# A change to a kernel

A Trainium2 kernel in Tile. Each change is traced through the code before it is run; then its result is given, and at the end why.

## The inputs

From the reference program:

~~~python
kernel_name = 'mk_recurrent_d2_jaxref_r4_4890a3'
~~~

The reference program's inputs, by name, type and shape:

~~~text
L0_attn_x: float32 [4, 1024, 512]
L0_attn_Wqkv: float32 [512, 1536]
L0_attn_bqkv: float32 [1536]
L0_attn_Wout: float32 [512, 512]
L0_attn_bout: float32 [512]
L0_attn_slopes: float32 [16]
L0_ffn_w_fc: float32 [2048, 512]
L0_ffn_w_proj: float32 [512, 2048]
L1_attn_wq: float32 [512, 512]
L1_attn_wk: float32 [512, 512]
L1_attn_wv: float32 [512, 512]
L1_attn_wo: float32 [512, 512]
L1_ffn_wq_gate: int32 [1408, 512]
L1_ffn_s_gate: float32 [1408]
L1_ffn_wq_up: int32 [1408, 512]
L1_ffn_s_up: float32 [1408]
L1_ffn_wq_down: int32 [512, 1408]
L1_ffn_s_down: float32 [512]
~~~

## The kernel

This version passes the check below. Parts that the changes do not touch are left out, as marked.

~~~python
import math
from collections import deque
from contextlib import ExitStack
import numpy as np
import concourse.bass as bass
import concourse.tile as tile
from concourse import mybir
from concourse.masks import make_identity
from concourse._compat import with_exitstack
F32 = mybir.dt.float32
F32R = mybir.dt.float32r
I32 = mybir.dt.int32
AF = mybir.ActivationFunctionType
ALU = mybir.AluOpType
AX = mybir.AxisListType
P = 128
B, N, D = 4, 1024, 512
NT = B * N
H, HD = 16, 32
KD = D // P
NTILE = NT // P
BLK = 512
TPB = BLK // P
NBLK = NT // BLK
# ... lines 25 to 27 left out
QEPS = 1e-6
@with_exitstack
def kernel_body(ctx, tc, ins, out):
    nc = tc.nc
    PSUM = bass.MemoryType.PSUM
    const = ctx.enter_context(tc.tile_pool(name="const", bufs=1))
    dram = ctx.enter_context(tc.tile_pool(name="dram", bufs=1, space=bass.MemoryType.DRAM))
# ... lines 35 to 37 left out
    def big(name):
        return psum.tile([P, 2, 512], F32, tag="big", name=name)
    def acc(name):
        return psum.tile([P, 512], F32, tag="acc", name=name)
    def tr(name):
        return psum.tile([P, 4, P], F32, tag="tr", name=name)
    x1 = dram.tile([NT, D], F32, tag="x1", name="x1")
    x1_t = x1.rearrange("(t p) d -> t p d", p=P)
    s0 = dram.tile([NT, D], F32, tag="s0", name="s0")
    s0_t = s0.rearrange("(t p) d -> t p d", p=P)
    ident = const.tile([P, P], F32, tag="ident", name="ident")
    make_identity(nc, ident)
    ones = const.tile([P, P], F32, tag="ones", name="ones")
    nc.vector.memset(ones, 1.0)
    eps5 = const.tile([P, 1], F32, tag="eps5", name="eps5")
    nc.vector.memset(eps5, 1e-5)
    eps6 = const.tile([P, 1], F32, tag="eps6", name="eps6")
    nc.vector.memset(eps6, 1e-6)
    less128 = const.tile([P, 1], F32, tag="less128", name="less128")
    nc.vector.memset(less128, -128.0)
    onesr = const.tile([P, P], F32R, tag="onesr", name="onesr")
    nc.vector.tensor_copy(onesr, ones)
    xpool = ctx.enter_context(tc.tile_pool(name="xn", bufs=2, reuse_waits="tile"))
    def xpair(name):
        return [xpool.tile([P, KD, BLK], F32, tag=f"xp{n}", name=f"{name}_{n}") for n in range(2)]
    es1 = ExitStack()
    w0 = es1.enter_context(tc.tile_pool(name="w0", bufs=1, reuse_waits="tile"))
    shared = ("wk", "wq", "wv", "wo")
    def shared_tile(tag, name):
        return w0.tile([P, KD, D], F32, tag=tag, name=name)
    layer0 = ctx.enter_context(ExitStack())
    st0 = [const.tile([P, TPB, 4], F32, tag=f"st0_{i}", name=f"st0_{i}") for i in range(NBLK)]
    st1 = const.tile([P, NTILE, 2], F32, tag="st1", name="st1")
    shift = const.tile([P, NTILE], F32, tag="shift", name="shift")
    one_i = const.tile([P, TPB], I32, tag="one_i", name="one_i")
    nc.vector.memset(one_i, 1)
    xnT_d = [dram.tile([KD, P, N], F32, tag=f"xnT{b}", name=f"xnT_d{b}") for b in range(B)]
    xp0_d = [
        [dram.tile([KD, P, BLK], F32, tag=f"xp0_{i}_{m}", name=f"xp0_d{i}_{m}") for m in range(2)]
        for i in range(NBLK)
    ]
    more_d = dram.tile([NBLK, BLK], F32, tag="more", name="more_d")
    def moments(pool, src, dst, name, pinned=False):
        n = src.shape[1] // 512
        bs = pool.tile([P, n, 6], F32, tag=f"bs{n}", name=f"bs_{name}")
        for c in range(n):
            seen = nc.vector.bn_stats(bs[:, c, :], src[:, c * 512 : (c + 1) * 512])
            if pinned:
                tc.keep_in_program_order(seen)
        nc.vector.bn_aggr(dst, bs.rearrange("p c s -> p (c s)"))
    def inv_std(v, eps):
        nc.scalar.activation(v, v, AF.Sqrt, bias=eps)
        nc.vector.reciprocal(v, v)
    def root(v, eps, pool, name, pinned=False):
        n = v.shape[1]
        w = pool.tile([P, 3, n], F32, tag="rw", name=f"rw_{name}")
        bits = pool.tile([P, n], I32, tag="rb", name=f"rb_{name}")
# ... lines 95 to 107 left out
    def norm1(blk, pool):
        ts = slice(blk * TPB, (blk + 1) * TPB)
        root(st1[:, ts, 1], 1e-5, pool, f"n{blk}", True)
        nc.vector.scalar_tensor_tensor(
            shift[:, ts], st1[:, ts, 0], -1.0, st1[:, ts, 1], ALU.mult, ALU.mult
        )
    def transpose_to(dst, src, name, on_scalar):
        t = tr(f"tr_{name}")
        for k in range(4):
            nc.tensor.transpose(t[:, k, :], src[:, k * P : (k + 1) * P], ident)
        if on_scalar:
            nc.scalar.copy(dst, t)
        else:
            nc.vector.tensor_copy(dst, t)
    NH0 = FF0 // P
    f0w = layer0.enter_context(tc.tile_pool(name="f0w", bufs=1, reuse_waits="tile"))
    f0s = layer0.enter_context(tc.tile_pool(name="f0s", bufs=2, reuse_waits="tile"))
# ... lines 125 to 129 left out
    wpj = [f0w.tile([P, D], F32R, tag=f"wpj{c}", name=f"wpj{c}") for c in range(wpj0)]
# ... lines 131 to 137 left out
    gam = {n: f0w.tile([P, 4], F32, tag=f"gam_{n}", name=f"gam_{n}") for n in chunks}
    part0 = {n: f0w.tile([P, NH0], F32, tag=f"part_{n}", name=f"part_{n}") for n in chunks}
    def raw0(n, c, use):
        w = f0s.tile([P, D], F32, tag="raw", name=f"raw_{n}{c}_{use}")
        tc.keep_in_program_order(nc.sync.dma_start(out=w, in_=chunks[n][c]))
        return w
    def magnitude(n, c, w):
        tc.keep_in_program_order(
            nc.vector.tensor_reduce(
                part0[n][:, c : c + 1], w, AX.X, ALU.add, apply_absolute_value=True
            )
        )
    def thresholds(n):
        tot = tr(f"tot_{n}")[:, 0, :]
        nc.tensor.matmul(tot[:, :NH0], lhsT=ones, rhs=part0[n], start=True, stop=True)
        g = gam[n]
        nc.vector.tensor_reduce(g[:, 0:1], tot[:, :NH0], AX.X, ALU.add)
        nc.vector.tensor_scalar(g[:, 0:1], g[:, 0:1], 1.0 / (FF0 * D), None, ALU.mult)
        nc.vector.tensor_scalar(g[:, 1:2], g[:, 0:1], QEPS, 0.5, ALU.add, ALU.mult)
        nc.vector.tensor_scalar(g[:, 2:3], g[:, 1:2], -1.0, None, ALU.mult)
        nc.vector.tensor_scalar(g[:, 3:4], g[:, 0:1], 0.5, None, ALU.mult)
    def ternary(n, c, w):
        if n == "fc":
            k, j = divmod(c, FF0 // D)
            dst = wfc[k][:, j * D : (j + 1) * D]
        else:
            dst = wpj[c]
        neg = f0s.tile([P, D], F32, tag="neg", name=f"neg_{n}{c}", bufs=1)
        tc.keep_in_program_order(
            nc.vector.tensor_scalar(neg, w, gam[n][:, 2:3], None, ALU.is_lt)
        )
        nc.vector.scalar_tensor_tensor(dst, w, gam[n][:, 1:2], neg, ALU.is_gt, ALU.subtract)
    def weights0():
        jobs = [(magnitude, n, c) for n in chunks for c in range(NH0)]
        jobs += [(ternary, "fc", c) for c in range(NH0)] + [(ternary, "pj", c) for c in range(wpj0)]
        w = raw0(*jobs[0][1:], 0)
        for m, (job, n, c) in enumerate(jobs):
            nxt = raw0(*jobs[m + 1][1:], m + 1) if m + 1 < len(jobs) else None
            if m == 2 * NH0:
                for each in chunks:
                    thresholds(each)
            job(n, c, w)
            w = nxt
            yield
    xparts = {}
    def ffn_in(blk):
        xparts[blk] = xpair(f"xp_{blk}")
        for m in range(2):
            tc.keep_in_program_order(
                nc.sync.dma_start(out=xparts[blk][m], in_=xp0_d[blk][m].rearrange("k p n -> p k n"))
            )
    with ExitStack() as es:
        psum = es.enter_context(
            tc.tile_pool(name="psum0", bufs=2, space=PSUM, reuse_waits="tile")
        )
        wp = es.enter_context(tc.tile_pool(name="a0w", bufs=1, reuse_waits="tile"))
        p2 = es.enter_context(tc.tile_pool(name="a0", bufs=2, reuse_waits="tile"))
        xt = {}
        def load_x(blk):
            for i in range(TPB):
                t = blk * TPB + i
                xt[t] = p2.tile([P, D], F32, tag="x", name=f"x0_{t}", bufs=4)
                nc.sync.dma_start(out=xt[t], in_=x_t[t])
# ... lines 201 to 204 left out
        held = [w.rearrange("p k n -> p (k n)") for j in range(2) for w in xpair(f"wqkv{j}")]
        wqkv = [w[:, : 3 * D] for w in held]
        bqk = wp.tile([P, 8], F32, tag="bqk", name="bqk")
# ... lines 208 to 215 left out
        slb = wp.tile([P, H], F32, tag="slb", name="slb")
        nc.sync.dma_start(out=slb, in_=ins["slopes"].partition_broadcast(P))
        slp = wp.tile([P, 4], F32, tag="slp", name="slp")
        nc.sync.dma_start(out=slp, in_=ins["slopes_p"])
        bdmask = wp.tile([P, P], F32, tag="bdmask", name="bdmask")
        nc.sync.dma_start(out=bdmask, in_=ins["c_bdmask"])
        kj = wp.tile([P, 1], F32, tag="kj", name="kj")
# ... lines 223 to 225 left out
        wout = wp.tile([P, KD, D], F32, tag="wout", name="wout")
        nc.sync.dma_start(out=wout, in_=ins["Wout"].rearrange("(k p) n -> p k n", p=P))
        dec = wp.tile([P, H, P], F32, tag="dec", name="dec")
        qdec = held[0][:, 3 * D :].rearrange("p (g i) -> p g i", i=P)
        kdec = wp.tile([P, H], F32, tag="kdec", name="kdec")
        blkdec = wp.tile([P, 4], F32, tag="blkdec", name="blkdec")
        state = [wp.tile([P, TPB + 1, P], F32, tag=f"st{g}", name=f"state{g}") for g in range(4)]
        xnTs, vs, oTs = {}, {}, {}
        mores = {}
        def moments0(blk):
            st = st0[blk]
            for i in range(TPB):
                t = blk * TPB + i
                moments(p2, xt[t], st[:, i, 0:2], f"a{t}", True)
            nc.vector.tensor_copy(st[:, :, 2], st[:, :, 1])
            inv_std(st[:, :, 1], eps5)
            xnTs[blk] = p2.tile([P, KD, BLK], F32, tag="xnT", name=f"xnT0_{blk}")
            norms0(blk)
        def norms0(blk):
            st = st0[blk]
            nc.vector.tensor_tensor(st[:, :, 3], st[:, :, 1], st[:, :, 1], ALU.mult)
            nc.vector.tensor_tensor(st[:, :, 3], st[:, :, 3], st[:, :, 2], ALU.mult)
            inv_std(st[:, :, 3], eps6)
            nc.gpsimd.dma_start(out=more_d[blk].rearrange("(i p) -> p i", p=P), in_=st[:, :, 3])
        def scale(blk):
            more = mores[blk] = p2.tile([P, BLK], F32, tag="s", name=f"more_{blk}")
            tc.keep_in_program_order(
                nc.sync.dma_start(out=more, in_=more_d[blk].partition_broadcast(P))
            )
            for k in range(KD):
                x = xnTs[blk][:, k, :]
                tc.keep_in_program_order(nc.gpsimd.tensor_tensor(x, x, more, ALU.mult))
        def split(blk, k):
            x = xnTs[blk][:, k, :]
            hi = p2.tile([P, BLK], F32, tag="xn", name=f"hi_{blk}_{k}")
            tc.keep_in_program_order(nc.scalar.copy(hi.bitcast(F32R), x))
            tc.keep_in_program_order(
                nc.vector.tensor_tensor(x.bitcast(F32R), x, hi, ALU.subtract)
            )
            for m, part in enumerate((hi, x)):
                tc.keep_in_program_order(nc.gpsimd.dma_start(out=xp0_d[blk][m][k], in_=part))
        def turn0(blk, i):
            st = st0[blk]
            t = blk * TPB + i
            xn = p2.tile([P, D], F32, tag="xn", name=f"xn0_{t}")
            nc.vector.tensor_scalar(
                xn, xt.pop(t), st[:, i, 0:1], st[:, i, 1:2], ALU.subtract, ALU.mult
            )
            transpose_to(xnTs[blk][:, :, i * P : (i + 1) * P], xn, f"x0_{t}", True)
        def values(blk, i):
            if i == 0:
                vs[blk] = p2.tile([P, TPB, D], F32, tag="v", name=f"v0_{blk}")
            a = acc(f"v0ps_{blk}_{i}")
            for k in range(KD):
                nc.tensor.matmul(
                    a, lhsT=xnTs[blk][:, k, i * P : (i + 1) * P], rhs=wqkv[k][:, 2 * D : 3 * D],
                    start=(k == 0), stop=(k == KD - 1),
                )
            nc.vector.tensor_tensor(vs[blk][:, i, :], a, vb, ALU.add)
        def output(blk, i):
            a = acc(f"wo0_{blk}_{i}")
            for g in range(4):
                nc.tensor.matmul(
                    a, lhsT=oTs[blk, g][:, i * P : (i + 1) * P], rhs=wout[:, g, :],
                    start=(g == 0), stop=(g == 3),
                )
            s = p2.tile([P, D], F32, tag="s", name=f"s0_{blk}_{i}")
            nc.vector.tensor_tensor(s, a, boutb, ALU.add)
            nc.sync.dma_start(out=s0_t[blk * TPB + i], in_=s)
        def project(blk, g):
            nm = f"{blk}_{g}"
            qT = p2.tile([P, BLK], F32, tag="qT", name=f"qT0_{nm}")
            kT = p2.tile([P, BLK], F32, tag="kT", name=f"kT0_{nm}")
# ... lines 299 to 308 left out
            qd = p2.tile([P, TPB, P], F32, tag="qd", name=f"qd0_{nm}")
# ... lines 310 to 314 left out
        def used(blk):
            return TPB if blk % 2 == 0 else TPB - 1
        def turn_k(blk, g, kT):
# ... lines 318 to 322 left out
            kd = p2.tile([P, TPB, P], F32, tag="kd", name=f"kd0_{nm}", bufs=1)
# ... lines 324 to 353 left out
        def scores(blk, g, qT, kT):
# ... lines 355 to 365 left out
            for pair in range(2):
                pt = p2.tile([P, 2, TPB, P], F32, tag="pt", name=f"pt0_{nm}_{pair}", bufs=3)
# ... lines 368 to 375 left out
        def outs(blk, g, qd, pts):
# ... lines 377 to 394 left out
            oTs[blk, g] = p2.tile([P, BLK], F32, tag="oT", name=f"oT0_{nm}", bufs=6)
# ... lines 396 to 398 left out
        xnTs[0] = p2.tile([P, KD, BLK], F32, tag="xnT", name="xnT0_0")
        for i in range(TPB + 1):
            if i < TPB:
                bs = p2.tile([P, 1, 6], F32, tag="bs1", name=f"bs_a{i}")
# ... lines 403 to 414 left out
        with tc.tile_pool(name="decw", bufs=1) as dp:
            cst = dp.tile([P, 3, P], F32, tag="cst", name="cst")
# ... lines 417 to 472 left out
    with ExitStack() as es:
        pp = es.enter_context(
            tc.tile_pool(name="psumf0", bufs=1, space=PSUM, reuse_waits="tile")
        )
        p2 = es.enter_context(tc.tile_pool(name="f0", bufs=2, reuse_waits="tile"))
        def tr0(name):
            return pp.tile([P, KD, P], F32, tag="tr", name=name)
        hparts, sums, mvs, x1s, xnTp = {}, {}, {}, {}, {}
        for c in range(wpj0, NH0):
            wpj.append(p2.tile([P, D], F32R, tag=f"wpj{c}", name=f"wpj{c}", bufs=1))
        rows = p2.tile([P, D], F32, tag="rows", name="rows", bufs=1)
        before = None
        def hidden(blk, c):
            nonlocal before
            xp = xparts[blk]
            a = pp.tile([P, BLK], F32, tag="fc", name=f"fc_{blk}_{c}", bufs=2)
# ... lines 489 to 494 left out
            h = p2.tile([P, BLK], F32, tag="h", name=f"h_{blk}_{c}", bufs=3)
            nc.scalar.activation(h, a, AF.Gelu, scale=gam["fc"][:, 0:1])
            hp = [
                p2.tile([P, BLK], F32R, tag=f"hp{n}", name=f"hp{n}_{blk}_{c}", bufs=10)
# ... lines 499 to 501 left out
            sq = p2.tile([P, BLK], F32, tag="sq", name=f"sq_{blk}_{c}")
            nc.scalar.activation(sq, h, AF.Square)
            nc.vector.tensor_tensor(hp[1], h, hp[0].bitcast(F32), ALU.subtract)
            if c == 0:
                sums[blk] = p2.tile([P, 2, BLK], F32, tag="sums", name=f"sums_{blk}")
            sm = sums[blk]
            if c == 1:
                nc.gpsimd.tensor_tensor(sm[:, 0, :], before[0], h, ALU.add)
                nc.vector.tensor_tensor(sm[:, 1, :], before[1], sq, ALU.add)
            elif c:
                nc.gpsimd.tensor_tensor(sm[:, 0, :], sm[:, 0, :], h, ALU.add)
                nc.vector.tensor_tensor(sm[:, 1, :], sm[:, 1, :], sq, ALU.add)
            before = h, sq
            hparts[blk, c] = hp
        def stats(blk):
            sm = sums.pop(blk)
            ms = tr0(f"ms_{blk}")[:, 0, : 2 * TPB].rearrange("p (n i) -> p n i", n=2)
            for i in range(TPB):
# ... lines 520 to 524 left out
            mv = mvs[blk] = p2.tile([P, 4, TPB], F32, tag="mv", name=f"mv_{blk}")
# ... lines 526 to 534 left out
        def proj(blk, i, c):
            t = blk * TPB + i
            if c == 0:
                ds[i] = pp.tile([P, D], F32, tag="pj", name=f"pj_{t}", bufs=5)
            for n in range(2):
                nc.tensor.matmul(
                    ds[i], lhsT=hparts[blk, c][n][:, i * P : (i + 1) * P], rhs=wpj[c],
                    start=(c == 0 and n == 0), stop=(c == NH0 - 1 and n == 1),
                )
        def gate(blk, i):
            t = blk * TPB + i
            mv = mvs[blk]
            last = blk == NBLK - 1 and i >= 2
            x = p2.tile([P, D], F32, tag="xl" if last else "xr", name=f"x0r_{t}")
            nc.sync.dma_start(out=x, in_=x_t[t])
            s = p2.tile([P, D], F32, tag="sl" if last else "s", name=f"s0_{t}")
            nc.sync.dma_start(out=s, in_=s0_t[t])
            sc = mv[:, 3, i : i + 1]
            y = p2.tile([P, D], F32, tag="y", name=f"y0_{t}")
            nc.vector.scalar_tensor_tensor(y, rows, mv[:, 0, i : i + 1], ds.pop(i), ALU.mult, ALU.add)
            th = x1s[t] = p2.tile([P, D], F32, tag="th", name=f"th0_{t}", bufs=5)
            nc.scalar.activation(th, y, AF.Tanh, scale=sc)
            nc.vector.scalar_tensor_tensor(th, th, 1.0, y, ALU.add, ALU.mult)
            nc.vector.scalar_tensor_tensor(th, th, sc, s, ALU.mult, ALU.mult)
            add, queue = (nc.vector, nc.gpsimd) if blk == NBLK - 1 else (nc.gpsimd, nc.sync)
            add.tensor_tensor(th, th, x, ALU.add)
            queue.dma_start(out=x1_t[t], in_=th)
            if blk < NBLK - 1:
                moments(p2, th, st1[:, t, :], f"c{t}")
            elif i == TPB - 1:
                for m in range(t - TPB + 1, t + 1):
                    moments(p2, x1s[m], st1[:, m, :], f"c{m}", True)
        def turn_out(blk, i):
            t = blk * TPB + i
            if i == 0:
                xnTp[blk] = p2.tile([P, KD, BLK], F32, tag="xnTp", name=f"xnTp_{blk}", bufs=1)
            xn = p2.tile([P, D], F32, tag="xn", name=f"xn1_{t}")
            nc.scalar.activation(
                xn, x1s.pop(t), AF.Identity, bias=shift[:, t : t + 1], scale=st1[:, t, 1:2]
            )
            tp = tr0(f"tr_x1_{t}")
# ... lines 576 to 578 left out
            if i == TPB - 1:
                b, h = divmod(blk, 2)
                nc.sync.dma_start(
                    out=xnT_d[b].rearrange("k p n -> p k n")[:, :, h * BLK : (h + 1) * BLK],
                    in_=xnTp.pop(blk),
                )
        es.enter_context(tc.manual_schedule(engines={mybir.EngineType.PE}))
        W = {}
        for g in range(NH0 * NBLK + 2 + 2 * TPB):
            blk, c = divmod(g, NH0)
            if g == NH0 * NBLK:
                for n in ("wk", "wq", "wv"):
                    W[n] = shared_tile(n, n)
                    tc.keep_in_program_order(
                        nc.gpsimd.dma_start(
                            out=W[n], in_=ins[n + "T"].rearrange("(k p) n -> p k n", p=P)
                        )
                    )
            if blk < NBLK:
                if c == 1 and blk + 1 < NBLK:
                    ffn_in(blk + 1)
                hidden(blk, c)
                if blk == 0 and wpj0 + c < NH0:
                    ternary("pj", wpj0 + c, raw0("pj", wpj0 + c, "f"))
            for i in range(TPB):
                q = g - 2 - 2 * i
                if 0 <= q < NH0 * NBLK:
                    proj(q // NH0, i, q % NH0)
            if c == 0 and blk == 1:
                rps = tr0("rows_ps").rearrange("p k c -> p (k c)")
                for w in range(NH0):
# ... lines 610 to 612 left out
                nc.scalar.copy(rows, rps)
            if blk and c == 1:
                stats(blk - 1)
            if blk and c % 2 and c < 2 * TPB:
                gate(blk - 1, c // 2)
            if blk and c == 12:
                norm1(blk - 1, p2)
            if 0 < blk < NBLK and c >= 14:
                turn_out(blk - 1, c - 14)
            if blk >= 2 and c in (0, 2):
                turn_out(blk - 2, 2 + c // 2)
    layer0.close()
    s1 = dram.tile([NT, D], F32, tag="s1", name="s1")
    s1_t = s1.rearrange("(t p) d -> t p d", p=P)
    sg, su, sg2, sgu = [
        const.tile([P, NH1], F32, tag=n, name=n) for n in ("sg", "su", "sg2", "sgu")
# ... lines 629 to 633 left out
    w1 = es1.enter_context(tc.tile_pool(name="a1w", bufs=1, reuse_waits="tile"))
    needed = []
# ... lines 636 to 641 left out
    def weight(stage, pool, pinned=False):
# ... lines 643 to 645 left out
        if n == "down":
            src = ins["wq_downT"][c * P : (c + 1) * P, :].rearrange("p (k n) -> p k n", n=P)
        else:
            src = ins[f"wq_{n}T"][:, c * P : (c + 1) * P].rearrange("(k p) n -> p k n", p=P)
        load = nc.sync.dma_start(out=q, in_=src)
        j = m // 4
        if j not in fours:
            tag = quads[j] if j < len(quads) else f"wf{j}"
            fours[j] = pool.tile([P, KD, D], F32, tag=tag, name=f"wf{j}")
        w = ws[n, c] = fours[j][:, m % 4, :].bitcast(F32R).rearrange("p (k n) -> p k n", n=P)
        if pinned:
            tc.keep_in_program_order(load)
        def less():
            if pinned:
                tc.keep_in_program_order(
                    nc.scalar.activation(w, q, AF.Identity, bias=less128)
                )
            else:
                nc.vector.tensor_scalar(w, q, -128.0, None, ALU.add)
        return less
    def parts1(blk, stage, pinned=False):
        b, h = divmod(blk, 2)
        xp = [a.bitcast(F32R) for a in xpair(f"xp1_{blk}")]
        for k in range(KD):
# ... lines 670 to 681 left out
    with ExitStack() as es:
        wp = es.enter_context(tc.tile_pool(name="a1c", bufs=1, reuse_waits="tile"))
        p2 = es.enter_context(tc.tile_pool(name="a1", bufs=2, reuse_waits="tile"))
        def ring(name):
            return pp.tile([P, 2, 512], F32, tag="ring", name=name, bufs=3)
        def acc1(name):
            return pp.tile([P, 512], F32, tag="acc1", name=name)
        TB = N // P
        QKS = 1.0 / math.sqrt(HD)
        xnTs, heads = {}, {}
        def load1(b):
            xnTs[b] = xpair(f"xnT1_{b}")
            for h in range(2):
                load = nc.sync.dma_start(
                    out=xnTs[b][h],
                    in_=xnT_d[b].rearrange("k p n -> p k n")[:, :, h * BLK : (h + 1) * BLK],
                )
                if b:
                    tc.keep_in_program_order(load)
        load1(0)
        cs = w1.tile([P, 2, N], F32, tag="cs", name="cs")
        nc.sync.dma_start(out=cs, in_=ins["c_rope"])
        twice = []
        turned_d = [
            dram.tile([8, 512], F32, tag=f"turned{i}", name=f"turned_d{i}") for i in range(2)
        ]
        partner = []
        for i in range(2):
            m2 = wp.tile([P, TPB, HD], F32, tag=f"m2_{i}", name=f"m2_{i}")
            nc.gpsimd.memset(m2, 0.0)
            twice.append(m2)
            rr = wp.tile([P, 512], F32, tag=f"rr_{i}", name=f"rr_{i}")
            nc.gpsimd.memset(rr, 0.0)
            partner.append(rr)
        def cols4(out, lhsT, rhs, start, stop):
            for r0 in range(0, P, HD):
                nc.tensor.matmul(
                    out[r0 : r0 + HD, :], lhsT=lhsT[:, r0 : r0 + HD], rhs=rhs,
                    start=start, stop=stop,
                )
        def late(i):
            t = NTILE - TPB + i
            x = p2.tile([P, D], F32, tag="x", name=f"x1_{t}", bufs=1)
            tc.keep_in_program_order(nc.sync.dma_start(out=x, in_=x1_t[t]))
            xn = p2.tile([P, D], F32, tag="xn", name=f"xn1_{t}", bufs=1)
            tc.keep_in_program_order(
                nc.scalar.activation(
                    xn, x, AF.Identity, bias=shift[:, t : t + 1], scale=st1[:, t, 1:2]
                )
            )
            return xn
        def late_turn(i, xn):
            cols = slice((TB - TPB + i) * P, (TB - TPB + i + 1) * P)
            tp = acc1(f"tr_x1_l{i}").rearrange("p (k c) -> p k c", c=P)
            for k in range(KD):
                nc.tensor.transpose(tp[:, k, :], xn[:, k * P : (k + 1) * P], ident)
            xt = p2.tile([P, KD, P], F32, tag="xt", name=f"xt_l{i}", bufs=1)
            nc.scalar.copy(xt, tp)
            nc.sync.dma_start(out=xnT_d[B - 1].rearrange("k p n -> p k n")[:, :, cols], in_=xt)
        def heads_in(b, g, bank, queues={}):
            nm = f"{b}_{g}"
            v = p2.tile([P, TB, P], F32, tag="v", name=f"v1_{nm}", bufs=3)
            kT = p2.tile([P, N], F32, tag="wkT", name=f"wkT1_{nm}", bufs=3)
            qT = p2.tile([P, N], F32, tag="wqT", name=f"wqT1_{nm}", bufs=3)
            heads[b, g] = v, kT, qT
            def turned(n, dst, half):
                xnT = xnTs[b][half]
                a = bank(f"{n}1_{nm}_{half}")
                for k in range(KD):
                    for j in range(2):
                        part = slice(j * 256, (j + 1) * 256)
                        cols4(
                            a[:, part], W[n][:, k, g * P : (g + 1) * P], xnT[:, k, part], k == 0 and j == 0, k == KD - 1 and j == 1,
                        )
                        if k < KD - 1 or j == 0:
                            yield
                cols = slice(half * 512, (half + 1) * 512)
                raw = p2.tile([P, 512], F32, tag="raw", name=f"raw_{n}_{nm}_{half}", bufs=3)
                nc.scalar.copy(raw, a)
                rr = partner[half]
                for r0 in range(0, P, HD):
                    swaps = (r0, r0 + HD // 4), (r0 + HD // 4, r0)
                    for queue, (d0, s0) in zip(queues.get((n, half), (nc.sync, nc.sync)), swaps):
                        queue.dma_start(
                            out=rr[d0 : d0 + HD // 4, :], in_=raw[s0 : s0 + HD // 4, :]
                        )
                nc.vector.tensor_tensor(dst[:, cols], a, cs[:, 0, cols], ALU.mult)
                nc.gpsimd.tensor_tensor(rr, rr, cs[:, 1, cols], ALU.mult)
                nc.gpsimd.tensor_tensor(dst[:, cols], dst[:, cols], rr, ALU.add)
                yield
            def straight(half):
                xnT = xnTs[b][half]
                a = bank(f"v1ps_{nm}_{half}")
                for i in range(TPB):
                    for k in range(KD):
# ... lines 777 to 779 left out
                        )
                        if k % 2 and (k < KD - 1 or i < TPB - 1):
                            yield
                nc.scalar.copy(
# ... lines 784 to 788 left out
            ]
        def total(z, part, kb, n):
            for h in range(4):
                nc.tensor.matmul(
                    z[h * HD : (h + 1) * HD, :], lhsT=ones[:, :HD], rhs=part[:, h, :],
                    start=(kb == 0), stop=(kb == n - 1),
                )
        def divide(u, yr, z):
            b, g, qh = u
            zs = p2.tile([P, 512], F32, tag="zs", name=f"zs_{b}_{g}_{qh}", bufs=1)
            nc.scalar.copy(zs, z)
            yT = p2.tile([P, 512], F32, tag=f"yT{qh}", name=f"yT_{b}_{g}_{qh}", bufs=5 + qh)
            for c in range(TPB):
                cols = slice(c * P, (c + 1) * P)
                nc.vector.reciprocal(zs[:, cols], zs[:, cols])
            nc.gpsimd.tensor_tensor(yT, yr, zs, ALU.mult)
            yTs[b][g, qh] = yT
        def wo_out(b, qh, yT, bank):
            def chain(i):
                a = bank(f"wo1_{b}_{i}")
                c0 = (i % TPB) * P
                for g in range(4):
                    for j in range(2):
                        cols = slice(j * 256, (j + 1) * 256)
                        cols4(
                            a[:, cols], yT[g, qh][:, c0 : c0 + P], W["wo"][:, g, cols],
                            g == 0 and j == 0, g == 3 and j == 1,
                        )
                        if g < 3 or j == 0:
                            yield
                so = p2.tile([P, D], F32, tag="so", name=f"so_{b}_{i}")
                nc.scalar.copy(so, a)
                nc.sync.dma_start(out=s1_t[b * TB + i], in_=so)
                yield
            return [chain(i) for i in range(qh * TPB, (qh + 1) * TPB)]
        spots = 0
        def spread(name):
            nonlocal spots
            spots += 1
            return ring(name)[:, 0, :] if spots % 2 else acc1(name)
        def advance(parts):
            nonlocal chain
            for _ in range(parts):
                if chain is not None:
                    next(chain)
        def top(u, j, pair, mx):
            b, g, qh = units[u]
            _, kT, qT = heads[b, g]
            qt, n = j // 2, j % 2
            sq = ring(f"sq_{u}_{j}_{pair}")
            q0 = qh * 512 + qt * P
            for hh in range(2):
                r = slice((2 * pair + hh) * HD, (2 * pair + hh + 1) * HD)
                nc.tensor.matmul(
                    sq[:, hh, :], lhsT=qT[r, q0 : q0 + P],
                    rhs=kT[r, n * 512 : (n + 1) * 512], start=True, stop=True,
                )
            nc.vector.tensor_reduce(mx[:, qt, 2 * pair : 2 * pair + 2, n], sq, AX.X, ALU.max)
        def turn_max(u):
            mt = p2.tile([P, TPB, HD], F32, tag="mt", name=f"mt_{u}")
            nc.vector.transpose(
                mt.rearrange("p q c -> p (q c)"), twice[u % 2].rearrange("p q c -> p (q c)")
            )
            at = turned_d[u % 2]
            to = at.rearrange("c (q i b) -> i c q b", q=TPB, i=4)
            for i in range(4):
                nc.sync.dma_start(out=to[i], in_=mt[i * HD : i * HD + 8])
            mTs[u] = p2.tile([P, 512], F32, tag="mT", name=f"mT_{u}")
            for h in range(4):
                nc.sync.dma_start(
                    out=mTs[u][h * HD : h * HD + 2, :], in_=at[2 * h : 2 * h + 2, :]
                )
        def expo(u, kb, pT):
            b, g, qh = units[u]
            _, kT, qT = heads[b, g]
            sks = [ring(f"sk_{u}_{kb}_{pair}") for pair in range(2)]
            for h in range(4):
                r = slice(h * HD, (h + 1) * HD)
                nc.tensor.matmul(
                    sks[h // 2][:, h % 2, :], lhsT=kT[r, kb * P : (kb + 1) * P],
                    rhs=qT[r, qh * 512 : (qh + 1) * 512], start=True, stop=False,
                )
            for h in range(4):
                r = slice(h * HD, h * HD + 2)
                nc.tensor.matmul(
                    sks[h // 2][:, h % 2, :], lhsT=onesr[r, :], rhs=mTs[u][r, :].bitcast(F32R),
# ... lines 875 to 880 left out
        def weigh(u, kb, pT, y):
            v = heads[units[u][0], units[u][1]][0]
            for h in range(4):
                r = slice(h * HD, (h + 1) * HD)
                nc.tensor.matmul(
                    y[r, :], lhsT=v[:, kb, r], rhs=pT[:, h, :],
                    start=(kb == 0), stop=(kb == TB - 1),
                )
        loaded = None
        def exps(e):
            if not 0 <= e < TB * nu:
                return
            u, kb = divmod(e, TB)
            pT = pTs[e] = p2.tile([P, 4, 512], F32, tag="pT", name=f"pT_{e}", bufs=3)
            expo(u, kb, pT)
            if u == nu - 2:
                return
            k0 = TB // 2 if u == nu - 1 else 0
            add = nc.vector if e + LAG >= TB * nu else nc.gpsimd
            if kb == k0 + 1:
                parts[u] = p2.tile([P, 4, 512], F32, tag="part", name=f"part_{u}")
                add.tensor_tensor(parts[u], pTs[e - 1], pT, ALU.add)
            elif kb > k0:
                add.tensor_tensor(parts[u], parts[u], pT, ALU.add)
        def raw1(name):
            return p2.tile([P, 512], F32, tag="raw", name=name, bufs=3)
        es.enter_context(tc.manual_schedule(engines={mybir.EngineType.PE}))
        units = [(b, g, qh) for b in range(B) for g in range(4) for qh in range(2)]
        nu, LAG = len(units), TB + 4
        yTs = {b: {} for b in range(B)}
        chain = None
        with tc.tile_pool(name="psumst", bufs=1, space=PSUM, reuse_waits="tile") as ps:
            banks = [ps.tile([P, 512], F32, tag=f"b{i}", name=f"first_{i}") for i in range(8)]
            firsts = [banks[i] for i in (0, 1, 5, 7, 4, 3)]
            queues = {
                ("wk", 0): (nc.sync, nc.scalar),
                ("wk", 1): (nc.sync, nc.gpsimd),
                ("wq", 0): (nc.sync, nc.scalar),
                ("wq", 1): (nc.sync, nc.gpsimd),
            }
            for m, c in enumerate(heads_in(0, 0, lambda name: firsts.pop(0), queues)):
                chain = c
                advance(8)
                if m == 3:
                    norm1(NBLK - 1, p2)
        pp = es.enter_context(
            tc.tile_pool(name="psuma", bufs=1, space=PSUM, reuse_waits="tile")
        )
        must, spare = deque(), deque()
        mx, mTs, pTs, ys, parts, lates, soon = {}, {}, {}, {}, {}, {}, {}
        for s in range(TB * nu + LAG + 1):
            e = s - LAG
            if s % (2 * TB) == 0 and s < TB * nu:
                assert not must
                n = s // (2 * TB) + 1
                if n < 4 * B:
                    b, g = divmod(n, 4)
                    two = (nc.sync, nc.gpsimd) if s == 0 else (nc.sync, nc.sync)
                    must.extend(
                        heads_in(
                            b, g, acc1, {(w, h): two for w in ("wk", "wq") for h in range(2)}
                        )
                    )
                    if g == 3 and b + 1 < B:
                        load1(b + 1)
                left = 2
            if s in soon and s < TB * nu:
                spare.extend(wo_out(*soon.pop(s), acc1))
            if s % 2 == 0:
                chain = None
                if spare and left and s < TB * nu:
                    chain = spare.popleft()
                    left -= 1
                elif must:
                    chain = must.popleft()
            if s == 2 * TB:
# ... lines 957 to 961 left out
                )
            if s % 4 == 0 and s // 4 < TPB:
                lates[s + 2] = s // 4, late(s // 4)
            if s < TB * nu:
                u, j = divmod(s, TB)
                if j == 0:
                    mx[u] = p2.tile([P, TPB, 4, 2], F32, tag="mx", name=f"mx_{u}")
                for pair in range(2):
                    top(u, j, pair, mx[u])
                if j == TB - 1:
                    m2 = twice[u % 2][:, :, :8].rearrange("p q (h c) -> p q h c", c=2)
                    w = p2.tile([P, TPB, 4, 2], F32, tag="m1", name=f"m1_{u}")
                    nc.vector.tensor_reduce(
                        w[:, :, :, 0], mx.pop(u), AX.X, ALU.max, negate=True
                    )
                    for out, sign in ((w[:, :, :, 1], -1.0), (m2[:, :, :, 0], 1.0)):
                        nc.scalar.activation(
                            out.bitcast(F32R), w[:, :, :, 0], AF.Copy, scale=sign
                        )
                    nc.vector.tensor_reduce(m2[:, :, :, 1], w, AX.X, ALU.add)
            late_exp = s >= TB * nu
            if late_exp:
                exps(e)
            if 1 <= e <= TB * nu:
                u, kb = divmod(e - 1, TB)
                if kb == 0:
                    ys[u] = pp.tile([P, 512], F32, tag="y", name=f"y_{u}")
                weigh(u, kb, pTs[e - 1], ys[u])
                if u >= nu - 2:
                    if kb == 0:
                        z_last = acc1(f"z_{u}")
                    if u < nu - 1 or kb < TB // 2:
                        total(z_last, pTs[e - 1], kb, TB)
                pTs.pop(e - 2, None)
                if kb == TB - 1:
                    yr = p2.tile([P, 512], F32, tag="yr", name=f"yr_{u}", bufs=1)
                    nc.scalar.copy(yr, ys[u])
                    ys[u] = yr
                    if u == nu - 2:
                        divide(units[u], ys.pop(u), z_last)
                        soon[s] = units[u][0], units[u][2], yTs[B - 1]
            held = 0
            zu = (s - 6) // TB - 2
            if s % TB == 0 and 0 < s <= TB * nu:
                turn_max(s // TB - 1)
            if s % TB == 6 and 0 <= zu < nu - 2:
                z = ring(f"z_{zu}")[:, 0, :] if zu == nu - 3 else acc1(f"z_{zu}")
                total(z, parts.pop(zu), 0, 1)
                divide(units[zu], ys.pop(zu), z)
                b, g, qh = units[zu]
                if g == 3:
                    soon[s + 4] = b, qh, yTs[b]
            elif s in lates:
                late_turn(*lates.pop(s))
            else:
                held = 1
                advance(1)
            if not late_exp:
                exps(e)
            advance(4 - held)
            if TB * nu - 12 <= s < TB * nu:
                nxt = weight(raw1, w0, True)
                if loaded:
                    loaded()
                loaded = nxt
                if s == TB * nu - 1:
                    loaded()
        soon = [*soon.values()]
        for new in soon:
            spare.extend(wo_out(*new, lambda name: ring(name)[:, 0, :]))
        for m, chain in enumerate(spare):
            advance(8)
            if m == 1:
                total(z_last, parts.pop(nu - 1), TB - 1, TB)
                divide(units[-1], ys.pop(nu - 1), z_last)
        xp1 = parts1(0, raw1, True)
        for chain in wo_out(*units[-1][::2], yTs[B - 1], spread):
            advance(8)
    def ffn1_slots():
        pp = es1.enter_context(
            tc.tile_pool(name="psumf1", bufs=1, space=PSUM, reuse_waits="tile")
        )
        wp = es1.enter_context(tc.tile_pool(name="f1w", bufs=1, reuse_waits="tile"))
        p2 = es1.enter_context(tc.tile_pool(name="f1", bufs=2, reuse_waits="tile"))
        es1.enter_context(tc.manual_schedule(engines={mybir.EngineType.PE}))
        def stage(name):
            return p2.tile([P, 512], F32, tag="stage", name=name, bufs=6)
        xp = xp1
        while len(ws) < len(needed):
            weight(stage, w0 if len(ws) < 4 * len(quads) else wp)()
        sdb = wp.tile([P, D], F32, tag="sdb", name="sdb")
        nc.sync.dma_start(out=sdb, in_=ins["s_down"].partition_broadcast(P))
        hparts, ds = {}, {}
        def gated(blk, c, xp):
            gu = []
            for n in ("gate", "up"):
                a = pp.tile([P, BLK], F32, tag="gu", name=f"{n}_{blk}_{c}", bufs=3)
                for k in range(KD):
                    for m in range(2):
                        nc.tensor.matmul(
                            a, lhsT=ws[n, c][:, k, :], rhs=xp[m][:, k, :],
                            start=(k == 0 and m == 0), stop=(k == KD - 1 and m == 1),
                        )
                gu.append(a)
            h = p2.tile([P, BLK], F32, tag="h", name=f"h1_{blk}_{c}", bufs=3)
            nc.scalar.activation(h, gu[0], AF.Tanh, scale=sg2[:, c : c + 1])
            nc.vector.scalar_tensor_tensor(h, h, 1.0, gu[0], ALU.add, ALU.mult)
            nc.vector.scalar_tensor_tensor(h, h, sgu[:, c : c + 1], gu[1], ALU.mult, ALU.mult)
            hp = [
                p2.tile([P, BLK], F32R, tag=f"hp{n}", name=f"hp1{n}_{blk}_{c}", bufs=10)
# ... lines 1072 to 1076 left out
        def down(blk, i, c):
            if c == 0:
                ds[i] = pp.tile([P, D], F32, tag="dn", name=f"dn_{blk}_{i}", bufs=5)
            w = ws["down", c].rearrange("p k n -> p (k n)")
            for n in range(2):
                nc.tensor.matmul(
                    ds[i], lhsT=hparts[blk, c][n][:, i * P : (i + 1) * P], rhs=w,
                    start=(c == 0 and n == 0), stop=(c == NH1 - 1 and n == 1),
                )
        def gate(blk, i):
            t = blk * TPB + i
            s = p2.tile([P, D], F32, tag="s", name=f"s1_{t}", bufs=4)
            nc.sync.dma_start(out=s, in_=s1_t[t])
            x = p2.tile([P, D], F32, tag="x", name=f"x2_{t}", bufs=4)
            nc.sync.dma_start(out=x, in_=x1_t[t])
            z = p2.tile([P, D], F32, tag="z", name=f"z1_{t}", bufs=4)
            th = p2.tile([P, D], F32, tag="th", name=f"th1_{t}", bufs=4)
            d = ds.pop(i)
            last = t == NTILE - 1
            for h in range(2 if last else 1):
                c = slice(h * D // 2, (h + 1) * D // 2) if last else slice(0, D)
                nc.vector.tensor_tensor(z[:, c], d[:, c], sdb[:, c], ALU.mult)
                nc.scalar.activation(th[:, c], z[:, c], AF.Tanh, scale=0.5)
                nc.vector.scalar_tensor_tensor(th[:, c], th[:, c], 1.0, z[:, c], ALU.add, ALU.mult)
                nc.vector.scalar_tensor_tensor(th[:, c], th[:, c], 0.5, s[:, c], ALU.mult, ALU.mult)
                (nc.vector if last else nc.gpsimd).tensor_tensor(th[:, c], th[:, c], x[:, c], ALU.add)
                nc.sync.dma_start(out=out_t[t][:, c], in_=th[:, c])
        order = [(n, c) for n in ("gate", "up", "down") for c in range(NH1)]
        most = const.tile([P, len(order)], F32, tag="most", name="most")
        for g in range(NH1 * NBLK + 2 + 2 * TPB):
            blk, c = divmod(g, NH1)
            if blk < NBLK:
                gated(blk, c, xp)
                if c == 5 and blk + 1 < NBLK:
                    nxt = parts1(blk + 1, stage)
                if c == NH1 - 1:
# ... lines 1113 to 1120 left out
            if 0 <= m < len(order):
                tc.keep_in_program_order(
                    nc.vector.tensor_reduce(
                        most[:, m : m + 1], ws[order[m]].bitcast(F32), AX.XY, ALU.max,
                        apply_absolute_value=True,
                    )
                )
            if m == len(order):
                over = const.tile([P, 1], F32, tag="over", name="over")
                nc.vector.tensor_reduce(over, most, AX.X, ALU.max)
            if m == len(order) + 2:
                tot = pp.tile([P, BLK], F32, tag="gu", name="tr_over", bufs=3)[0:1, :P]
                nc.tensor.transpose(tot, over, ident)
                top = const.tile([1, 1], F32, tag="top", name="top")
                nc.vector.tensor_reduce(top, tot, AX.X, ALU.max)
                nc.vector.tensor_scalar(top, top, 4095.5, None, ALU.is_gt)
                again = const.tile([1, 1], I32, tag="again", name="again")
                nc.vector.tensor_copy(again, top)
        return again
    def ffn1_whole():
        nonlocal psum
        psum = es1.enter_context(
            tc.tile_pool(name="psum1w", bufs=2, space=PSUM, reuse_waits="tile")
        )
        wp = es1.enter_context(tc.tile_pool(name="f1ww", bufs=1, reuse_waits="tile"))
        p2 = es1.enter_context(tc.tile_pool(name="f1wp", bufs=2, reuse_waits="tile"))
        sg = wp.tile([P, NH1], F32, tag="sg", name="sgw")
        nc.sync.dma_start(out=sg, in_=ins["s_gate"])
        su = wp.tile([P, NH1], F32, tag="su", name="suw")
        nc.sync.dma_start(out=su, in_=ins["s_up"])
        sdb = wp.tile([P, D], F32, tag="sdb", name="sdbw")
        nc.sync.dma_start(out=sdb, in_=ins["s_down"].partition_broadcast(P))
        sg2 = wp.tile([P, NH1], F32, tag="sg2", name="sg2w")
        nc.vector.tensor_scalar(sg2, sg, 0.5, None, ALU.mult)
        sgu = wp.tile([P, NH1], F32, tag="sgu", name="sguw")
        nc.vector.tensor_tensor(sgu, sg2, su, ALU.mult)
        wg, wu, wd = [], [], []
        def weight(n, c, src, lst):
            q = p2.tile([P, KD, P], I32, tag="wint", name=f"{n}_int{c}w", bufs=4)
            nc.sync.dma_start(out=q, in_=src)
            w = wp.tile([P, KD, P], F32, tag=f"w{n}{c}", name=f"w{n}{c}w")
            nc.vector.tensor_scalar(w, q, -128.0, None, ALU.add)
            lst.append(w)
        for c in range(NH1):
# ... lines 1165 to 1172 left out
        def prep2(blk):
            for i in range(TPB):
                t = blk * TPB + i
                x2[t] = p2.tile([P, D], F32, tag="x", name=f"x2_{t}w", bufs=8)
                nc.sync.dma_start(out=x2[t], in_=x1_t[t])
            xnT = p2.tile([P, KD, BLK], F32, tag="xnT", name=f"xnT2_{blk}w")
            for i in range(TPB):
                t = blk * TPB + i
                xn = p2.tile([P, D], F32, tag="xn", name=f"xn2_{t}w")
                nc.gpsimd.tensor_scalar(
                    xn, x2[t], st1[:, t, 0:1], st1[:, t, 1:2], ALU.subtract, ALU.mult
                )
# ... lines 1185 to 1189 left out
        def gated(blk, xnT):
            hs = []
            for c in range(NH1):
# ... lines 1193 to 1199 left out
                h = p2.tile([P, BLK], F32, tag="h", name=f"h1_{blk}_{c}w", bufs=13)
                nc.scalar.activation(h, gu[:, 0, :], AF.Tanh, scale=sg2[:, c : c + 1])
                nc.vector.scalar_tensor_tensor(h, h, 1.0, gu[:, 0, :], ALU.add, ALU.mult)
                nc.vector.scalar_tensor_tensor(
                    h, h, sgu[:, c : c + 1], gu[:, 1, :], ALU.mult, ALU.mult
# ... lines 1205 to 1207 left out
        def down(blk, hs):
            for i in range(TPB):
                t = blk * TPB + i
                s = p2.tile([P, D], F32, tag="s", name=f"s1_{t}w")
# ... lines 1212 to 1218 left out
                z = p2.tile([P, D], F32, tag="z", name=f"z1_{t}w")
                nc.vector.tensor_tensor(z, d, sdb, ALU.mult)
                th = p2.tile([P, D], F32, tag="th", name=f"th1_{t}w")
                nc.scalar.activation(th, z, AF.Tanh, scale=0.5)
                nc.vector.scalar_tensor_tensor(th, th, 1.0, z, ALU.add, ALU.mult)
                nc.vector.scalar_tensor_tensor(th, th, 0.5, s, ALU.mult, ALU.mult)
                nc.gpsimd.tensor_tensor(th, th, x2.pop(t), ALU.add)
# ... lines 1226 to 1246 left out
    inv = (f32(1.0) / f32(10000.0) ** (np.arange(0, HD, 2, dtype=f32) / f32(HD))).astype(f32)
# ... lines 1248 to 1262 left out
):
# ... lines 1264 to 1292 left out
    for name, v in given.items():
        v = np.ascontiguousarray(v)
        arrays[f"in_{name}"] = v
        ins[name] = nc.dram_tensor(
            f"in_{name}", v.shape, mybir.dt.from_np(v.dtype), kind="ExternalInput"
        ).ap()
    out = nc.dram_tensor("out", (NT, D), F32, kind="ExternalOutput").ap()
# ... lines 1300 to 1304 left out
~~~

## The check

Each version is built for the chip and then run in the instruction-level simulator with its race detector on. The run must end, and the outputs must be finite and agree with the reference within bounds. A version can fail by a data race, a semaphore race, a deadlock, NaN or inf, wrong values, a read of memory that it has not written, or a refusal by the build. The simulator fills memory that was never written with NaN and refuses most reads of bytes that still belong to an earlier tile. Tile gives a tile its slot at its first write; tiles of one tag take their slots in the order in which the code first writes them, while other ready work may be reordered; a deadlock over slots is found when the kernel is built.

## Change 1, to the kernel above

~~~diff
--- before.py
+++ after.py
@@ -705,6 +705,10 @@
         turned_d = [
             dram.tile([8, 512], F32, tag=f"turned{i}", name=f"turned_d{i}") for i in range(2)
         ]
+        groups_d = [dram.tile([P, 64], F32, tag=f"groups{i}", name=f"groups_d{i}") for i in range(2)]
+        inverse_d = [
+            dram.tile([2, HD, HD], F32, tag=f"inverse{i}", name=f"inverse_d{i}") for i in range(2)
+        ]
         partner = []
         for i in range(2):
             m2 = wp.tile([P, TPB, HD], F32, tag=f"m2_{i}", name=f"m2_{i}")
@@ -793,9 +797,51 @@
                     z[h * HD : (h + 1) * HD, :], lhsT=ones[:, :HD], rhs=part[:, h, :],
                     start=(kb == 0), stop=(kb == n - 1),
                 )
+        def sums_of(u, part, c):
+            if c == 0:
+                groups[u] = p2.tile([P, 64], F32, tag="groups", name=f"groups_{u}", bufs=1)
+            t = p2.tile([P, 256], F32, tag="keys", name=f"keys_{u}_{c}", bufs=1)
+            nc.vector.transpose(t, part.rearrange("p h q -> p (h q)")[:, c * 256 : (c + 1) * 256])
+            nc.vector.tensor_reduce(
+                groups[u][:, 8 * c : 8 * c + 8], t.rearrange("p (c a) -> p c a", a=HD), AX.X, ALU.add
+            )
+        def gather(u):
+            back = p2.tile([P, 64], F32, tag="back", name=f"back_{u}", bufs=1)
+            nc.vector.transpose(back, groups.pop(u))
+            at = groups_d[u % 2]
+            nc.sync.dma_start(out=at, in_=back)
+            sides[u] = p2.tile([P, 256], F32, tag="keys", name=f"sides_{u}", bufs=1)
+            nc.sync.dma_start(
+                out=sides[u][:HD, :].rearrange("c (i x) -> c i x", i=4),
+                in_=at.rearrange("(i c) x -> c i x", i=4),
+            )
+        def invert(u):
+            b, g, qh = units[u]
+            inv = p2.tile([P, 64], F32, tag="inv", name=f"inv_{u}", bufs=1)
+            nc.vector.tensor_reduce(
+                inv[:HD, :], sides.pop(u)[:HD, :].rearrange("c (i x) -> c x i", i=4), AX.X, ALU.add
+            )
+            nc.vector.reciprocal(inv[:HD, :], inv[:HD, :])
+            at = inverse_d[u % 2]
+            nc.sync.dma_start(
+                out=at.rearrange("a c b -> c a b"),
+                in_=inv[:HD, :].rearrange("c (a b) -> c a b", a=2),
+            )
+            zss[u] = p2.tile([P, 512], F32, tag="zs", name=f"zs_{b}_{g}_{qh}", bufs=1)
+            for h in range(4):
+                row = at[h // 2, 16 * (h % 2) : 16 * (h % 2) + 16, :]
+                nc.sync.dma_start(
+                    out=zss[u][h * HD : (h + 1) * HD, :],
+                    in_=row.rearrange("c b -> (c b)").partition_broadcast(HD),
+                )
+        def times(u, yr):
+            b, g, qh = units[u]
+            yT = p2.tile([P, 512], F32, tag=f"yT{qh}", name=f"yT_{b}_{g}_{qh}", bufs=5 + qh)
+            nc.gpsimd.tensor_tensor(yT, yr, zss.pop(u), ALU.mult)
+            yTs[b][g, qh] = yT
         def divide(u, yr, z):
             b, g, qh = u
-            zs = p2.tile([P, 512], F32, tag="zs", name=f"zs_{b}_{g}_{qh}", bufs=1)
+            zs = p2.tile([P, 512], F32, tag="mT", name=f"zs_{b}_{g}_{qh}")
             nc.scalar.copy(zs, z)
             yT = p2.tile([P, 512], F32, tag=f"yT{qh}", name=f"yT_{b}_{g}_{qh}", bufs=5 + qh)
             for c in range(TPB):
@@ -927,6 +973,7 @@
             tc.tile_pool(name="psuma", bufs=1, space=PSUM, reuse_waits="tile")
         )
         must, spare = deque(), deque()
+        groups, sides, zss = {}, {}, {}
         mx, mTs, pTs, ys, parts, lates, soon = {}, {}, {}, {}, {}, {}, {}
         for s in range(TB * nu + LAG + 1):
             e = s - LAG
@@ -943,7 +990,7 @@
                     )
                     if g == 3 and b + 1 < B:
                         load1(b + 1)
-                left = 2
+                left = 2 if n < 4 * B else TB
             if s in soon and s < TB * nu:
                 spare.extend(wo_out(*soon.pop(s), acc1))
             if s % 2 == 0:
@@ -979,6 +1026,24 @@
                             out.bitcast(F32R), w[:, :, :, 0], AF.Copy, scale=sign
                         )
                     nc.vector.tensor_reduce(m2[:, :, :, 1], w, AX.X, ALU.add)
+            zu, at = divmod(s - 6, TB)
+            zu -= 2
+            for u, i in ((zu, at), (zu - 1, at + TB)):
+                if 0 <= u < nu - 2:
+                    if i < 4:
+                        for c in (2 * i, 2 * i + 1):
+                            sums_of(u, parts[u], c)
+                        if i == 3:
+                            parts.pop(u)
+                    elif i == 4:
+                        gather(u)
+                    elif i == 6:
+                        invert(u)
+                    elif i == 8:
+                        times(u, ys.pop(u))
+                        b, g, qh = units[u]
+                        if g == 3:
+                            soon[s + 2] = b, qh, yTs[b]
             late_exp = s >= TB * nu
             if late_exp:
                 exps(e)
@@ -994,24 +1059,16 @@
                         total(z_last, pTs[e - 1], kb, TB)
                 pTs.pop(e - 2, None)
                 if kb == TB - 1:
-                    yr = p2.tile([P, 512], F32, tag="yr", name=f"yr_{u}", bufs=1)
+                    yr = p2.tile([P, 512], F32, tag="yr", name=f"yr_{u}")
                     nc.scalar.copy(yr, ys[u])
                     ys[u] = yr
                     if u == nu - 2:
                         divide(units[u], ys.pop(u), z_last)
                         soon[s] = units[u][0], units[u][2], yTs[B - 1]
             held = 0
-            zu = (s - 6) // TB - 2
             if s % TB == 0 and 0 < s <= TB * nu:
                 turn_max(s // TB - 1)
-            if s % TB == 6 and 0 <= zu < nu - 2:
-                z = ring(f"z_{zu}")[:, 0, :] if zu == nu - 3 else acc1(f"z_{zu}")
-                total(z, parts.pop(zu), 0, 1)
-                divide(units[zu], ys.pop(zu), z)
-                b, g, qh = units[zu]
-                if g == 3:
-                    soon[s + 4] = b, qh, yTs[b]
-            elif s in lates:
+            if s in lates:
                 late_turn(*lates.pop(s))
             else:
                 held = 1
~~~

### Trace

1. Hunks in order.
   - DRAM tiles `groups_d[2]` of [128,64] and `inverse_d[2]` of [2,32,32].
   - New functions `sums_of`, `gather`, `invert`, `times`, with p2 tags `groups`, `keys`, `back`, `inv` (bufs=1 each). `zs` is now written by DMA.
   - `divide` takes its `zs` from tag `mT`.
   - New dicts `groups, sides, zss`.
   - `left` becomes TB in the last group.
   - A new stepper sits in the s loop.
   - `yr` goes from 1 to 2 slots.
   - The old `z`/`total`/`divide` block goes, with its ring or acc1 tile. `soon` moves to s+2.

2. Is the index arithmetic of the sum right? `part` flattens to [128,2048]. Chunk c has 256 columns, or 8 blocks of 32. The Trainium skill's VectorE page says that the DVE transpose works in independent 32×32 blocks. So t[32i+r, 32j+a] = part[32i+a, 256c+32j+r]. Reducing over a gives groups[32i+r, x], x = 8c+j, for flat column 32x+r over the keys of quadrant i. Chunks c=0..7 write columns 0..63, all of `groups`.
   `back` transposes two blocks: back[32i+c, 32a+b] holds x = 32a+c, r = b. The load makes sides[c, i, x'] = at[32i+c, x'], 4×64 = 256 columns on 32 partitions. `"c (i x) -> c x i"` reduced over i adds the four quadrants. Thus inv[c, 32a+b] belongs to flat column 1024a+32c+b, which is the row-major offset of `inverse_d[a, c, b]`.
   Head h owns flat columns 512h..512h+511, so a = h//2 and c from 16(h%2) for 16 rows, exactly `row`. Broadcast to 32 partitions at h*HD, this matches the old `total` layout. Values close as correct.

3. Who writes the bytes first? `sides` and `inv` are written and read only on `[:HD, :]`. `zss[u]` gets four 32-partition writes, so all 128 are filled. `back` and `t` are written whole. Nothing unwritten is read.

4. When does the stepper fire? With TB=8, unit u gets i=0 at s=8u+22, gather at 8u+26, invert at 8u+28, and i=8 (second tuple, at=0) at 8u+30. For u=0 these are 22, 26, 28, 30. At s=0, divmod(-6,8) = (-1,2), zu=-3: idle. For u=29 (nu-3) they are 254, 258, 260, 262; the loop ends at 268. `exps` finishes parts[u] at s=8u+19, before 22. `ys[u]` becomes `yr` at 8u+20, before 30.

5. Do slots cycle?
   - `part`, 2 slots: u+2 is first written at 8u+29; u's last read is 8u+25.
   - `keys`, 1 slot: eight t tiles through 8u+25, `sides` from 26 to 28, next t at 30. At s=8u+30, groups[u+1] starts after gather popped groups[u].
   - `zs`, 1 slot: written at 8u+28, read at 8u+30, next at 8u+36.
   - `yr`, 2 slots: yr_{u+2} at 8u+36, after times(u).
   
   All close in program order.

6. Can `divide` in tag `mT` block? Unit 30's divide is at e-1=247, s=260. mTs[30] was made at s=248 and mTs[31] at 256, so `zs_30` takes mTs[30]'s slot. Its last reader is `expo` at e=247, s=259, one trip earlier. The second divide comes after the loop, past mTs[31]'s last read at s=267. It closes.

7. Does the later yT production exhaust yT0 (5) or yT1 (6), with PE in program order? Up to unit 29, yT0 of batch b, group g is written at 64b+16g+30; yT1 at 64b+16g+38. For b below 3, `soon` falls at 64b+80 and 64b+88. A chain takes eight advances, two trips.
   - b=0: qh0 chains run at 80, 82, 96, 98; qh1 at 112, 114, 128, 130.
   - The sixth yT0 (b=1, g=1) is written at 110, after trip 99. The seventh yT1 (b=1, g=2) is at 134, after trip 131.
   - b=2: qh0 chains at 208, 210, 224, 226. At s=240, n=16, so left=8 and the four qh1 chains run at 240..247. The b=3 seventh yT1 is at 262.
   
   With left=2 the last two would not have run in the loop; the new `left` closes that.

8. `assert not must`: six must chains plus at most two spare ones fill eight pair slots per sixteen trips. In the group at 240 nothing is added to `must`. The assertion holds.

9. acc1 is one bank. `z_last` for unit 30 begins at s=253. The last spare chain ended at 247, so no chain holds the bank. Unit 31's `z_last` comes at 261, after divide at 260 reads the former. Removing the z ring tile only shortens the ring's sequence. `total` keeps its two callers for the last two units.

10. Names: the loop rebinds `u, i, c, b, g, qh, at`. `u, kb` are assigned again before their next use, and the nested functions take their own parameters or locals. `ys.pop(u)` happens once per unit, and `parts.pop` once per unit except unit 30, which has no `parts`.

11. Ordering through DRAM: `groups_d[u % 2]` is stored then loaded, and `inverse_d` likewise, the same tracked-tile form as `turned_d`. The skill's DMA page says that a dependent DMA must wait on the first one's semaphore; Tile supplies the waits from recorded accesses. Both sides name the same dram tile, so read-after-write and the reuse two units later are recorded. VectorE has no two-tensor instruction here, and GpSimd touches SBUF only. Partition steps are on DRAM views; SBUF views keep dim 0.

12. Space, bytes per partition.
    - p2: v, wkT, wqT 36864; raw 6144; x, xn, xt 6144; yT 22528; so 4096; mt 1024; mT 4096; zs 2048; pT 24576; part 16384; yr 4096; mx, m1 512; new tags 256+1024+256+256 = 1792. Sum 130304.
    - wp 5120, cs 8192, w0 32768, xpool 32768: 209152.
    - const: about 3000 from the printed tiles, giving about 212150 against about 208 KiB.
    
    This is close, and left-out lines could add const or w1 tiles, so the total is not certain. The printed lines fit.

13. Weighing: indices, slots, chain counts and banks all close. The riskiest new access is the broadcast load of `zss[u]` from `inverse_d`, closed by the store through the same dram tile and the layout match in step 2. The remaining doubt is the few hundred bytes of SBUF. The forecast is a pass.

Verdict before the run: it passes the check (chance of passing: 82 in 100).

### Result

The version passed the check.

## Why change 1 passed

A near version deadlocked:

~~~text
DeadlockException: Deadlock detected!
Tile yT_3_2_1_23303 (needed by I-23304, InstTensorTensor from kernel.py::840) is waiting for a slot of tag 'yT1' of pool 'a1' (bufs=6); all of that tag's slots are held by yT_2_0_1_18158, yT_2_1_1_19087, yT_2_2_1_20016, yT_2_3_1_20945, yT_3_0_1_21874, yT_3_1_1_22760.
Tile wo1_2_6_23429 (needed by I-23430, InstMatmult from kernel.py::722) is waiting for a slot of tag 'acc1' of pool 'psuma' (bufs=1); all of that tag's slots are held by z_31_23298.
If the tiles on a line above must be live at the same time, raise bufs= for their tag or give some of them another tag.
  line 1357, in kernel: with tile.TileContext(nc) as tc:
~~~

From that version to this one:

~~~diff
--- before.py
+++ after.py
@@ -991,5 +991,5 @@
                     if g == 3 and b + 1 < B:
                         load1(b + 1)
-                left = 2
+                left = 2 if n < 4 * B else TB
             if s in soon and s < TB * nu:
                 spare.extend(wo_out(*soon.pop(s), acc1))
~~~

The place that could most easily have broken is the end of the `wo` chains for batch 2. The change moves `soon` from `s + 4` after trip 8u+22 to `s + 2` after trip 8u+30. Batch 2's chains therefore become ready at s=208 and s=216, instead of 202 and 210.

With two chains per sixteen trips, they start at 208, 210, 224, 226, 240 and 242, leaving `wo1_2_6` and `wo1_2_7`. No spare chain is picked from s=256. In the passing kernel the first pair could start at 202 and 204, so all eight started by 242; the earlier `soon` protected it.

The near version's message shows the consequence. `wo1_2_6` wants the one `acc1` slot, held by `z_31`, and `yT_3_2_1` wants a `yT1` slot, whose holders include batch 2's four. After the loop, the leftover chain comes before `total(z_last, ...)` and `divide`, which run at `m == 1`. PE is under `manual_schedule`, so that order likely cannot be swapped, and `z_31` is never freed.

`left = 2 if n < 4 * B else TB` applies at s=240, where n=16 and no `must` chains are added. The last four start at 240, 242, 244 and 246, ending before `z_30` at 253. The rule, one slot until its last reader, comes from the code and the message.

On a chip. No chip run of this version is shown, and a pass in the simulator leaves that open.

The trace in hindsight. The forecast was right. Step 7 decided it: it counted the chains and named the two that `left = 2` would leave over. Step 9 checked that `acc1` is free before `z_last`, though no step followed the leftover chains past the loop to `z_31`.

Step 12 is false at "Sum 130304": `norm1(NBLK - 1, p2)` also places `rw` (48 bytes, two slots) and `rb` (16 bytes, two slots) there, so the printed tags come to 130432 before padding, and "209152" becomes 209280. Its open doubt over left-out `const` and `w1` tiles is settled by the result: the build found the space.

Step 8's six `must` chains rest on `heads_in`, partly left out; the six entries of `firsts` support the count.

To carry over. When a change makes work ready later in a loop that starts a limited number of chains per group, recount the last group: leftovers must not need a slot held by a tile whose release comes after them in a fixed engine order.
